# A change to a kernel

A Trainium2 kernel in Tile. Each change is traced through the code before it is run; then its result is given, and at the end why.

## The inputs

From the reference program:

~~~python
kernel_name = 'mk_macaron_d1_jaxref_r8_122c66'
~~~

The reference program's inputs, by name, type and shape:

~~~text
L0_attn_x: float32 [4, 512, 512]
L0_attn_Wq: float32 [512, 4096]
L0_attn_Wk: float32 [512, 1024]
L0_attn_Wv: float32 [512, 1024]
L0_attn_Wo: float32 [4096, 512]
L0_attn_bo: float32 [512]
L0_ffn_Wq: float32 [64, 512]
L0_ffn_Wr: float32 [48, 64]
L0_ffn_aux_keys: float32 [128, 64]
L0_ffn_aux_values: float32 [128, 512]
L0_ffn_Wvd: float32 [32, 512]
L0_ffn_Wvu: float32 [512, 32]
L0_ffn_Wu1: float32 [128, 512]
L0_ffn_bu1: float32 [128]
L0_ffn_Wu2: float32 [1, 128]
L0_ffn_bu2: float32 [1]
L0_ffn_gate_w1: float32 []
L0_ffn_gate_bias: float32 []
L0_ffn_log_rel: float32 [128]
~~~

## The kernel

This version passes the check below.

~~~python
import math
from contextlib import ExitStack
import numpy as np
import concourse.bass as bass
import concourse.tile as tile
from concourse import mybir
from concourse.masks import make_identity
from concourse._compat import with_exitstack
F32 = mybir.dt.float32
F32R = mybir.dt.float32r
AF = mybir.ActivationFunctionType
ALU = mybir.AluOpType
AX = mybir.AxisListType
P = 128
B, T, C = 4, 512, 512
H, G, D = 32, 8, 128
REP = H // G
NT = B * T // P
TPB = T // P
NCH = C // P
BOT, RDIM, NSLOT, VB = 64, 48, 128, 32
EPS = 1e-5
NEG = -3.0e38
BIG = 3.0e38
FCW = NCH * (BOT + P) + 3 * P + NSLOT + 2 * BOT + RDIM + 3
GELU_C = 2.0 * math.sqrt(2.0 / math.pi)
QK = D ** -0.5
@with_exitstack
def block_kernel(ctx: ExitStack, tc: tile.TileContext, a: dict, out: bass.AP):
    nc = tc.nc
    V, S, PL, PE, SY = nc.vector, nc.scalar, nc.gpsimd, nc.tensor, nc.sync
    cp = ctx.enter_context(tc.tile_pool(name="cp", bufs=1))
    sp = ctx.enter_context(tc.tile_pool(name="sp", bufs=2))
    pp = ctx.enter_context(tc.tile_pool(name="pp", bufs=2, space=bass.MemoryType.PSUM))
    dp = ctx.enter_context(tc.tile_pool(name="dp", bufs=1, space=bass.MemoryType.DRAM))
    S.preload_act_table_set("natural_log_exp_and_others")
    def ps(tag, bufs, name):
        return pp.tile([P, 512], F32, tag=tag, bufs=bufs, name=name)
    def ps_proj(name):
        return ps("pj", 2, name)
    def ps_t(name):
        return ps("pt", 2, name)
    def const(name, shape, src=None, dt=F32):
        t = cp.tile(shape, dt, tag=name, name=name)
        if src is not None:
            SY.dma_start(t, src)
        return t
    acc = {}
    def acc_tile(t):
        acc[t] = sp.tile([P, C], F32, tag="acc", bufs=9, name=f"acc{t}")
        return acc[t]
    x_ap = a["x"]
    def xrow(ap, t):
        return ap[t * P : (t + 1) * P, :]
    ident = const("ident", [P, P])
    make_identity(nc, ident)
    mv1 = const("mv1", [P, NT, 2])
    negm1 = const("negm1", [P, NT])
    r1 = const("r1", [P, NT])
    nv1 = const("nv1", [P, NT])
    ln1 = const("ln1", [P, NT])
    gt1 = const("gt1", [P, NT])
    mv3 = const("mv3", [P, NT, 2])
    r3 = const("r3", [P, NT])
    nv3 = const("nv3", [P, NT])
    ln3 = const("ln3", [P, NT])
    gt3 = const("gt3", [P, NT])
    ls1 = const("ls1", [P, NT])
    ls3 = const("ls3", [P, NT])
    def bn(x_tile, mv):
        st = sp.tile([P, 6], F32, tag="st6", bufs=3, name="st6")
        V.bn_stats(st, x_tile)
        V.bn_aggr(mv, st)
    def rstd(var, mean, r, negm, k):
        ve = sp.tile([P, k], F32, tag="ve", bufs=2, name="ve")
        y = sp.tile([P, k], F32, tag="yy", bufs=2, name="yy")
        w = sp.tile([P, k], F32, tag="yw", bufs=2, name="yw")
        V.tensor_scalar_add(ve, var, EPS)
        S.activation(y, ve, AF.Ln)
        S.activation(y, y, AF.Exp, scale=-0.5)
        V.tensor_mul(w, y, y)
        V.tensor_mul(w, w, ve)
        V.tensor_scalar(w, w, -0.5, 1.5, ALU.mult, ALU.add)
        V.tensor_mul(r, y, w)
        V.tensor_scalar_mul(negm, mean, -1.0)
    def stats1(t, k):
        s = slice(t, t + k)
        rstd(mv1[:, s, 1], mv1[:, s, 0], r1[:, s], negm1[:, s], k)
    for t in range(TPB):
        SY.dma_start(acc_tile(t), xrow(x_ap, t))
        bn(acc[t], mv1[:, t, :])
    stats1(0, TPB)
    fc = const("fc", [P, FCW], a["fc"])
    off = [0]
    def part(n, rows=P):
        off[0] += n
        return fc[:rows, off[0] - n : off[0]]
    fw = part(NCH * 192).rearrange("p (c f) -> p c f", c=NCH)
    lr, bu1, wu2 = part(NSLOT), part(P), part(P)
    kt, wr, wrt = part(NSLOT), part(2 * BOT, RDIM), part(RDIM, BOT)
    nbu2, ngw1, ngb = part(1), part(1), part(1)
    for t in range(TPB, 2 * TPB):
        SY.dma_start(acc_tile(t), xrow(x_ap, t))
        bn(acc[t], mv1[:, t, :])
    for t in range(2 * TPB, NT, 2):
        tag, bufs = ("tt", 3) if t < NT - 2 else ("qq", 4)
        xt = sp.tile([P, 2, C], F32, tag=tag, bufs=bufs, name=f"xs{t}")
        SY.dma_start(xt, x_ap[t * P : (t + 2) * P, :].rearrange("(u p) c -> p u c", p=P))
        for u in range(2):
            bn(xt[:, u, :], mv1[:, t + u, :])
    stats1(TPB, NT - TPB)
    for c_ in (nbu2, ngw1, ngb):
        V.tensor_scalar_mul(c_, c_, -1.0)
    ones = const("ones", [P, P])
    V.memset(ones, 1.0 / (B * T))
    gm = const("gm", [P, 2, 2 * NSLOT], None, F32R)
    p0 = ps_t("p_rk")
    PE.matmul(p0[:RDIM, :NSLOT], wrt, kt[:BOT], start=True, stop=True)
    rkt = sp.tile([P, NSLOT], F32, tag="f1", bufs=6, name="rkt")
    V.tensor_copy(rkt[:RDIM], p0[:RDIM, :NSLOT])
    p1 = ps_t("p_g")
    PE.matmul(p1[:, :NSLOT], wr, rkt[:RDIM], start=True, stop=True)
    gs = sp.tile([P, 2 * NSLOT], F32, tag="f1", bufs=6, name="gs")
    V.tensor_scalar_mul(gs[:, :NSLOT], p1[:, :NSLOT], 1.0 / math.sqrt(RDIM))
    V.tensor_scalar_mul(gs[:, NSLOT:], kt, 1.0 / math.sqrt(BOT))
    V.tensor_copy(gm[:, 0, :], gs)
    V.tensor_sub(gm[:, 1, :], gs, gm[:, 0, :].bitcast(F32))
    avt = sp.tile([P, NCH, P], F32, tag="rt", bufs=5, name="avt")
    wvd = sp.tile([P, NCH, P], F32, tag="rt", bufs=5, name="wvd")
    wvu = sp.tile([P, C], F32, tag="rt", bufs=5, name="wvu")
    SY.dma_start(avt, a["avt"])
    SY.dma_start(wvd, a["wvd"])
    SY.dma_start(wvu, a["wvu"])
    cos = const("cos", [P, T], a["cos"])
    sin = const("sin", [P, T], a["sin"])
    mask = const("mask", [P, T], a["mask"])
    v2 = kt
    ws = const("ws", [P, C], None, F32R)
    def late_consts():
        p2 = ps("po", 1, "p_v2")
        for c in range(NCH):
            PE.matmul(p2[:, :P], avt[:, c, :], wvd[:, c, :], start=(c == 0), stop=(c == NCH - 1))
        V.tensor_copy(v2, p2[:, :P])
        S.mul(wvu, wvu, 0.5)
        S.copy(ws, wvu)
        for q in (32, 96):
            PL.tensor_sub(ws[q : q + 32], wvu[q : q + 32], ws[q : q + 32].bitcast(F32))
    zst = {}
    MAIN = dict(h=("h", 4), ht=("ht", 1), f=("f1", 6), p=("pt", 2), j=("pj", 2))
    SIDE = dict(h=("h", 4), ht=("qq", 4), f=("pb", 8), p=("psc", 2), j=("pj", 2))
    def ffn_front(ts_, xs, negm, r, lcols, lsum, tags=MAIN):
        nm = f"{ts_[0]}"
        U = len(ts_)
        def fp(k, what):
            return ps(*tags[k], f"p{what}{nm}")
        def ft(what):
            return sp.tile([P, U, P], F32, tag=tags["f"][0], bufs=tags["f"][1], name=f"{what}{nm}")
        pj = fp("j", "fp")
        for u in range(U):
            h = sp.tile([P, C], F32, tag=tags["h"][0], bufs=tags["h"][1], name=f"h{nm}{u}")
            PL.tensor_scalar(h, xs[u], negm[:, u : u + 1], r[:, u : u + 1], ALU.add, ALU.mult)
            pt = fp("p", f"ht{u}")
            for c in range(NCH):
                PE.transpose(pt[:, c * P : (c + 1) * P], h[:, c * P : (c + 1) * P], ident)
            ht = sp.tile([P, NCH, P], F32, tag=tags["ht"][0], bufs=tags["ht"][1], name=f"ht{nm}{u}")
            S.copy(ht.rearrange("p c t -> p (c t)"), pt)
            for c in range(NCH):
                PE.matmul(
                    pj[:, u * 192 : u * 192 + 192],
                    ht[:, c, :],
                    fw[:, c, :],
                    start=(c == 0),
                    stop=(c == NCH - 1),
                )
        ab = sp.tile([P, 2, U], F32, tag="ab", bufs=4, name=f"ab{nm}")
        V.tensor_scalar(ab[:, 0, :], r, 0.5, 1.0, ALU.mult, ALU.add)
        V.scalar_tensor_tensor(ab[:, 1, :], r, 0.5, negm, ALU.mult, ALU.mult)
        for u in range(U):
            S.activation(
                xs[u], xs[u], AF.Identity, scale=ab[:, 0, u : u + 1], bias=ab[:, 1, u : u + 1]
            )
        pjv = pj[:, : U * 192].rearrange("p (u f) -> p u f", u=U)
        q = ft("fq")
        S.copy(
            q.rearrange("p u (e d) -> p u e d", e=2),
            pjv[:, :, :BOT].unsqueeze(2).broadcast_to([P, U, 2, BOT]),
        )
        xg = ft("xg")
        V.tensor_add(xg, pjv[:, :, BOT:], bu1.unsqueeze(1).broadcast_to([P, U, P]))
        yield
        pq = fp("p", "q")
        for u in range(U):
            PE.transpose(pq[:, u * P : (u + 1) * P], q[:, u, :], ident)
        qt = sp.tile([P, U, P], F32R, tag=tags["f"][0], bufs=tags["f"][1], name=f"qt{nm}")
        pqv = pq[:, : U * P].rearrange("p (u t) -> p u t", u=U)
        S.copy(qt, pqv)
        V.tensor_sub(qt[64:128], pqv[64:128], qt[64:128].bitcast(F32))
        pr = fp("p", "r")
        for u in range(U):
            o = pr[:, u * 256 : (u + 1) * 256]
            PE.matmul(o, qt[:, u, :], gm[:, 0, :], start=True, stop=False)
            PE.matmul(o, qt[:, u, :], gm[:, 1, :], start=False, stop=True)
        prv = pr[:, : U * 256].rearrange("p (u a n) -> p u a n", u=U, a=2)
        lrb = lr.unsqueeze(1).broadcast_to([P, U, NSLOT])
        rs, at_, rp = ft("rs"), ft("at"), ft("rp")
        V.tensor_add(rs, prv[:, :, 0, :], lrb)
        V.tensor_add(at_, prv[:, :, 1, :], lrb)
        m8 = sp.tile([P, U, 8], F32, tag="m8", bufs=2, name=f"m8{nm}")
        for u in range(U):
            V.max(m8[:, u, :], rs[:, u, :])
            V.match_replace(rp[:, u, :], m8[:, u, :], rs[:, u, :], NEG)
        V.tensor_tensor(rp, rp, rs, ALU.is_equal)
        V.scalar_tensor_tensor(rp, rp, NEG, at_, ALU.mult, ALU.add)
        mx = sp.tile([P, U], F32, tag="mx", bufs=3, name=f"mx{nm}")
        V.tensor_reduce(mx, rp, AX.X, ALU.max, negate=True)
        for u in range(U):
            S.activation(
                rp[:, u, :], rp[:, u, :], AF.Exp, bias=mx[:, u : u + 1], accum_out=lsum[:, u : u + 1]
            )
        yield
        g1 = ft("g1")
        S.activation(g1, xg, AF.Square)
        PL.tensor_scalar(g1, g1, 0.044715, 1.0, ALU.mult, ALU.add)
        PL.tensor_mul(g1, g1, xg)
        V.tensor_scalar_max(g1, g1, -27.0)
        S.activation(g1, g1, AF.Exp, scale=-GELU_C)
        PL.tensor_mul(xg, xg, wu2.unsqueeze(1).broadcast_to([P, U, P]))
        S.activation(g1, g1, AF.Ln, bias=1.0)
        S.activation(g1, g1, AF.Exp, scale=-1.0)
        for u in range(U):
            V.tensor_tensor_reduce(
                out=g1[:, u, :],
                in0=g1[:, u, :],
                in1=xg[:, u, :],
                scale=1.0,
                scalar=0.0,
                op0=ALU.mult,
                op1=ALU.add,
                accum_out=lcols[:, u : u + 1],
            )
        return rp
    def ffn_mid(ts_, rp, g, keep, tags=MAIN):
        nm = f"{ts_[0]}"
        U = len(ts_)
        def fp(k, what):
            return ps(*tags[k], f"p{what}{nm}")
        if g is not None:
            for u in range(U):
                V.tensor_scalar_mul(rp[:, u, :], rp[:, u, :], g[:, u : u + 1])
        pw = fp("p", "w")
        for u in range(U):
            PE.transpose(pw[:, u * P : (u + 1) * P], rp[:, u, :], ident)
        wt = sp.tile([P, U * P], F32, tag=tags["f"][0], bufs=tags["f"][1], name=f"wt{nm}")
        S.copy(wt, pw[:, : U * P])
        pz = fp("p", "z")
        PE.matmul(pz[:, : U * P], v2, wt, start=True, stop=True)
        if keep:
            z = cp.tile([P, U * P], F32R, tag=f"z{nm}", name=f"z{nm}")
        else:
            z = sp.tile([P, U * P], F32R, tag="zt", bufs=2, name=f"zt{nm}")
        S.copy(z, pz[:, : U * P])
        V.tensor_sub(z[64:128], pz[64:128, : U * P], z[64:128].bitcast(F32))
        for u, t in enumerate(ts_):
            zst[t] = z[:, u * P : (u + 1) * P]
        return z
    def logvar(var, r, nv):
        vh = sp.tile([P, NT], F32, tag="lv0", bufs=1, name="vh")
        w = sp.tile([P, NT], F32, tag="lv1", bufs=1, name="lvw")
        d = sp.tile([P, NT], F32, tag="lv2", bufs=1, name="lvd")
        e = sp.tile([P, NT], F32, tag="lv3", bufs=1, name="lve")
        V.tensor_mul(vh, r, r)
        V.tensor_mul(vh, vh, var)
        V.tensor_scalar_add(w, vh, 1.0)
        V.tensor_scalar_add(d, w, -1.0)
        S.activation(w, w, AF.Ln)
        V.tensor_scalar(e, d, 0.0, None, ALU.is_equal)
        V.tensor_scalar_max(d, d, 1e-30)
        V.reciprocal(d, d)
        V.tensor_mul(d, d, w)
        V.tensor_add(d, d, e)
        V.tensor_mul(d, d, vh)
        s = sp.tile([P, 1], F32, tag="lvs", bufs=1, name="lvs")
        V.tensor_reduce(s, d, AX.X, ALU.add)
        pm = ps("py", 1, "pmean")
        PE.matmul(pm[:, :1], ones, s, start=True, stop=True)
        V.tensor_scalar_add(s, pm[:, :1], 1e-6)
        V.reciprocal(s, s)
        V.tensor_scalar(d, d, s, 0.5, ALU.mult, ALU.mult)
        V.tensor_scalar(nv, d, -0.5, 1.0 / 1.5, ALU.add, ALU.mult)
    def gate(lcols, nv, lsum, g, k):
        e = sp.tile([P, k], F32, tag="ge", bufs=2, name="ge")
        li = sp.tile([P, k], F32, tag="gl", bufs=2, name="gl")
        V.reciprocal(li, lsum)
        V.tensor_scalar(e, lcols, nbu2, -80.0, ALU.subtract, ALU.max)
        S.activation(e, e, AF.Exp, scale=-1.0)
        V.tensor_scalar_add(e, e, 1.0)
        V.reciprocal(e, e)
        V.scalar_tensor_tensor(e, e, 2.5 / 1.5, nv, ALU.mult, ALU.add)
        V.tensor_scalar(e, e, 0.0, 1.0, ALU.max, ALU.min)
        V.tensor_scalar(e, e, ngw1, ngb, ALU.mult, ALU.add)
        V.tensor_scalar_min(e, e, 80.0)
        S.activation(e, e, AF.Exp)
        V.tensor_scalar_add(e, e, 1.0)
        V.reciprocal(e, e)
        V.scalar_tensor_tensor(e, e, 0.05, e, ALU.is_ge, ALU.mult)
        V.tensor_mul(g, e, li)
    def ffn_back(t, xt, gcol=None, tag=("pt", 2), split=False):
        po = ps(*tag, f"pfo{t}")
        PE.matmul(po, zst[t], ws, start=True, stop=True)
        if split:
            y = sp.tile([P, C], F32, tag="h", bufs=4, name=f"fy{t}")
            S.activation(y, po, AF.Copy, scale=gcol)
            PL.tensor_add(xt, y, xt)
        elif gcol is None:
            V.tensor_add(xt, po, xt)
        else:
            V.scalar_tensor_tensor(xt, po, gcol, xt, ALU.mult, ALU.add)
    xh, xl = {}, {}
    rr2 = const("rr2", [P, NT, 2])
    mv2 = const("mv2", [P, NT, 2])
    def ln2_rstd(t, k):
        c = slice(t, t + k)
        rstd(mv2[:, c, 1], mv2[:, c, 0], rr2[:, c, 0], rr2[:, c, 1], k)
    def ln2(t):
        xt = acc[t]
        rr = rr2[:, t, :]
        h = sp.tile([P, C], F32, tag="h", bufs=4, name=f"xn{t}")
        PL.tensor_scalar(h, xt, rr[:, 1:2], rr[:, 0:1], ALU.add, ALU.mult)
        k = t // 2
        if t % 2 == 0:
            xh[k] = sp.tile([P, NCH, 256], F32R, tag="xh", bufs=4, name=f"xh{k}")
            xl[k] = sp.tile([P, NCH, 256], F32R, tag="xl_", bufs=4, name=f"xl{k}")
        pt = ps_t(f"pxt{t}")
        for c in range(NCH):
            PE.transpose(pt[:, c * P : (c + 1) * P], h[:, c * P : (c + 1) * P], ident)
        pv = pt.rearrange("p (c t) -> p c t", c=NCH)
        o = (t % 2) * P
        S.copy(xh[k][:, :, o : o + P], pv)
        V.tensor_sub(xl[k][:, :, o : o + P], pv, xh[k][:, :, o : o + P].bitcast(F32))
    runs = [(0, (0,))] + [(g, (0, 1)) for g in range(1, G)]
    runs += [(0, (1, 2, 3))] + [(g, (2, 3)) for g in range(1, G)]
    units, first = [], []
    for w, (g, bs) in enumerate(runs):
        first.append(len(units))
        for b in bs:
            last = w == len(runs) - 1 and b == B - 1
            units += [(w, g, b, i) for i in ((3, 2, 1, 0) if last else range(TPB))]
    n_units = len(units)
    def add_bo(*ts_):
        bo = sp.tile([P, C], F32, tag="h", bufs=4, name=f"bo{ts_[0]}")
        SY.dma_start(bo, a["bo"].partition_broadcast(P))
        for t in ts_:
            PL.tensor_add(acc[t], acc[t], bo)
    raw, W = {}, {}
    SLOTS = dict(kv=("wkv", 2), q=("wq", 4), o=("wo", 4))
    def fetch_w(w, kind, r, tag=("wraw", 1)):
        g = runs[w][0]
        n = 2 * g if kind == "kv" else g * REP + r
        raw[w, kind, r] = sp.tile([P, 2, 512], F32, tag=tag[0], bufs=tag[1], name=f"raw{kind}{w}_{r}")
        SY.dma_start(raw[w, kind, r], a["w" + kind][n : n + 2].rearrange("r p c -> p r c"))
    def split_w(w, kind, r):
        tag, bufs = SLOTS[kind]
        src = raw.pop((w, kind, r))
        for u in range(2):
            t = sp.tile([P, 2, 512], F32R, tag=tag, bufs=bufs, name=f"w{kind}{w}_{r + u}")
            S.copy(t[:, 0, :], src[:, u, :])
            PL.tensor_sub(t[:, 1, :], src[:, u, :], t[:, 0, :].bitcast(F32))
            W[w, kind, r + u] = t
    def proj(dst, w, k):
        for c in range(NCH):
            wh = w[:, 0, c * P : (c + 1) * P]
            wl = w[:, 1, c * P : (c + 1) * P]
            PE.matmul(dst, wh, xh[k][:, c, :], start=(c == 0), stop=False)
            PE.matmul(dst, wh, xl[k][:, c, :], start=False, stop=False)
            PE.matmul(dst, wl, xh[k][:, c, :], start=False, stop=(c == NCH - 1))
    def rope(pq, ct, st, shape, hi, lo, name):
        n = pq.shape[1]
        t1 = sp.tile([P, 512], F32, tag="rt", bufs=5, name=f"t1{name}")[:, :n]
        rr = sp.tile([P, 512], F32, tag="rt", bufs=5, name=f"rr{name}")[:, :n]
        def v(x, o=0, k=P):
            x = x[o : o + k]
            return x.rearrange("p (u t) -> p u t", u=shape) if shape > 1 else x
        def tb(x, o=0, k=P):
            x = x[o : o + k]
            return x.unsqueeze(1).broadcast_to([k, shape, n // shape]) if shape > 1 else x
        V.tensor_mul(v(t1), v(pq), tb(ct))
        V.tensor_mul(v(rr, 0, 64), v(pq, 64, 64), tb(st, 64, 64))
        V.tensor_mul(v(rr, 64, 64), v(pq, 0, 64), tb(st, 0, 64))
        PL.tensor_add(rr, rr, t1)
        S.copy(hi, rr)
        PL.tensor_sub(lo, rr, hi.bitcast(F32))
        return rr
    KV = {}
    QQ = {}
    def kv_proj(hf, g, b, pairs=(0, 1)):
        nm = f"{hf}_{g}_{b}_{pairs[0]}"
        n = 256 * len(pairs)
        c = slice(pairs[0] * 256, pairs[0] * 256 + n)
        if pairs[0] == 0:
            kk = sp.tile([P, 2, 512], F32R, tag="kk", bufs=2, name=f"kk{nm}")
            vv = sp.tile([P, 2, 512], F32R, tag="vv", bufs=2, name=f"vv{nm}")
        else:
            kk, vv, kr = KV[(g, b)]
        pk = ps_proj(f"pk{nm}")
        for u, p in enumerate(pairs):
            proj(pk[:, u * 256 : (u + 1) * 256], W[hf, "kv", 0], b * 2 + p)
        rr = rope(pk[:, :n], cos[:, c], sin[:, c], 1, kk[:, 0, c], kk[:, 1, c], f"k{nm}")
        pv = ps_proj(f"pv{nm}")
        for u, p in enumerate(pairs):
            proj(pv[:, u * 256 : (u + 1) * 256], W[hf, "kv", 1], b * 2 + p)
        vt = sp.tile([P, 512], F32, tag="rt", bufs=5, name=f"vt{nm}")
        S.copy(vt[:, :n], pv[:, :n])
        pt = ps_t(f"pvt{nm}")
        for j in range(n // P):
            PE.transpose(pt[:, j * P : (j + 1) * P], vt[:, j * P : (j + 1) * P], ident)
        S.copy(vv[:, 0, c], pt[:, :n])
        V.tensor_sub(vv[:, 1, c], pt[:, :n], vv[:, 0, c].bitcast(F32))
        if pairs[0] == 0:
            KV[(g, b)] = (kk, vv, rr)
    def q_proj(hf, g, b, p):
        nm = f"{hf}_{g}_{b}_{p}"
        qs = []
        for u in range(2):
            pq = ps_proj(f"pq{nm}_{u}")
            for w in range(2):
                proj(pq[:, w * 256 : (w + 1) * 256], W[hf, "q", 2 * u + w], b * 2 + p)
            qq = sp.tile([P, 2, 512], F32R, tag="qq", bufs=4, name=f"qq{nm}_{u}")
            rr = rope(
                pq,
                cos[:, p * 256 : (p + 1) * 256],
                sin[:, p * 256 : (p + 1) * 256],
                2,
                qq[:, 0, :],
                qq[:, 1, :],
                f"q{nm}_{u}",
            )
            qs.append((qq, rr))
        QQ[(g, b, p)] = qs
    PP = {}
    def part_a(hf, g, b, i):
        kk, vv, kr = KV[(g, b)]
        n = (i + 1) * P
        pr = []
        for r in range(REP):
            qq, rr = QQ[(g, b, i // 2)][r // 2]
            o = (r % 2) * 256 + (i % 2) * P
            s = ps("psc", 2, f"s{hf}{g}{b}{i}{r}")
            if i == 0:
                PE.matmul(s[:, :n], rr[:, o : o + P], kr[:, :n], start=True, stop=True)
            else:
                PE.matmul(s[:, :n], qq[:, 0, o : o + P], kk[:, 0, :n], start=True, stop=False)
                PE.matmul(s[:, :n], qq[:, 0, o : o + P], kk[:, 1, :n], start=False, stop=False)
                PE.matmul(s[:, :n], qq[:, 1, o : o + P], kk[:, 0, :n], start=False, stop=True)
            pb = sp.tile([P, 512], F32, tag="pb", bufs=8, name=f"pb{hf}{g}{b}{i}{r}")
            mx = sp.tile([P, 2], F32, tag="amx", bufs=6, name=f"mx{hf}{g}{b}{i}{r}")
            V.tensor_tensor_reduce(
                out=pb[:, :n],
                in0=s[:, :n],
                in1=mask[:, T - n :],
                scale=-QK,
                scalar=BIG,
                op0=ALU.add,
                op1=ALU.min,
                accum_out=mx[:, 0:1],
            )
            S.activation(
                pb[:, :n], pb[:, :n], AF.Exp, scale=-1.0, bias=mx[:, 0:1], accum_out=mx[:, 1:2]
            )
            V.reciprocal(mx[:, 1:2], mx[:, 1:2])
            PL.tensor_scalar(pb[:, :n], pb[:, :n], mx[:, 1:2], 1.0, ALU.mult, ALU.mult)
            pr.append(pb)
        PP[(g, b, i)] = pr
    def part_b(hf, g, b, i):
        kk, vv, kr = KV[(g, b)]
        pr = PP.pop((g, b, i))
        nm = f"{hf}{g}{b}{i}"
        po = ps("po", 1, f"po{nm}")
        for j in range(i + 1):
            pt = ps_t(f"ppt{nm}{j}")
            for r in range(REP):
                PE.transpose(pt[:, r * P : (r + 1) * P], pr[r][:, j * P : (j + 1) * P], ident)
            tt = sp.tile([P, 2, 512], F32R, tag="tt", bufs=3, name=f"tt{nm}{j}")
            S.copy(tt[:, 0, :], pt)
            V.tensor_sub(tt[:, 1, :], pt, tt[:, 0, :].bitcast(F32))
            vh = vv[:, 0, j * P : (j + 1) * P]
            vl = vv[:, 1, j * P : (j + 1) * P]
            PE.matmul(po, vh, tt[:, 0, :], start=(j == 0), stop=False)
            PE.matmul(po, vl, tt[:, 0, :], start=False, stop=False)
            PE.matmul(po, vh, tt[:, 1, :], start=False, stop=(j == i))
        ot = sp.tile([P, 2, 512], F32R, tag="ot", bufs=1, name=f"ot{nm}")
        S.copy(ot[:, 0, :], po)
        V.tensor_sub(ot[:, 1, :], po, ot[:, 0, :].bitcast(F32))
        return ot
    def part_c(hf, g, b, i, ot):
        py = ps("py", 1, f"py{hf}{g}{b}{i}")
        for r in range(REP):
            w = W[hf, "o", r]
            oh = ot[:, 0, r * P : (r + 1) * P]
            ol = ot[:, 1, r * P : (r + 1) * P]
            PE.matmul(py, oh, w[:, 0, :], start=(r == 0), stop=False)
            PE.matmul(py, oh, w[:, 1, :], start=False, stop=False)
            PE.matmul(py, ol, w[:, 0, :], start=False, stop=(r == REP - 1))
        xt = acc[b * TPB + i]
        V.tensor_add(xt, py, xt)
    x1_d = dp.tile([B * T, C], F32, tag="x1d", name="x1d")
    z_d = dp.tile([P, 2 * TPB * P], F32, tag="zd", name="z_d")
    x2_d = dp.tile([2 * TPB * P, C], F32, tag="x2d", name="x2d")
    base_d = dp.tile([2 * TPB * P, C], F32, tag="based", name="based")
    def ffn1_front(t0, xs, tags=MAIN):
        c = slice(t0, t0 + 2)
        return ffn_front((t0, t0 + 1), xs, negm1[:, c], r1[:, c], ln1[:, c], ls1[:, c], tags)
    def ffn1_gate(t0, k):
        c = slice(t0, t0 + k)
        gate(ln1[:, c], nv1[:, c], ls1[:, c], gt1[:, c], k)
    def ffn1_rest(t0, rp):
        ffn1_gate(t0, 2)
        yield
        ffn_mid((t0, t0 + 1), rp, gt1[:, t0 : t0 + 2], False)
        yield
    def ffn1_acc(t0):
        ts_ = (t0, t0 + 1)
        rp = yield from ffn1_front(t0, [acc[t] for t in ts_])
        yield from ffn1_rest(t0, rp)
        for t in ts_:
            ffn_back(t, acc[t])
            bn(acc[t], mv2[:, t, :])
        ln2_rstd(t0, 2)
        yield
        for t in ts_:
            ln2(t)
        add_bo(*ts_)
    def ffn1_spill(t0):
        ts_ = (t0, t0 + 1)
        xs = []
        for t in ts_:
            xt = sp.tile([P, C], F32, tag="h", bufs=4, name=f"xf{t}")
            SY.dma_start(xt, xrow(x_ap, t))
            xs.append(xt)
        rp = yield from ffn1_front(t0, xs)
        yield from ffn1_rest(t0, rp)
        for t, xt in zip(ts_, xs):
            ffn_back(t, xt)
            bn(xt, mv2[:, t, :])
            SY.dma_start(xrow(x1_d, t), xt)
        ln2_rstd(t0, 2)
    def load_x1(t):
        xt = acc_tile(t)
        SY.dma_start(xt, xrow(x1_d, t))
        yield
        ln2(t)
        add_bo(t)
    col3 = {t: t for t in range(3 * TPB)}
    col3.update({14: 12, 15: 13, 13: 14, 12: 15})
    def ffn3(*ts_):
        xs = []
        for t in ts_:
            if t < 2 * TPB:
                xt = sp.tile([P, C], F32, tag="h", bufs=4, name=f"xg{t}")
                SY.dma_start(xt, xrow(x2_d, t))
            else:
                xt = acc[t]
            xs.append(xt)
            bn(xt, mv3[:, col3[t], :])
        k, t0 = len(ts_), ts_[0]
        c = slice(col3[t0], col3[t0] + k)
        nm = sp.tile([P, k], F32, tag="nm3", bufs=2, name=f"nm3{t0}")
        rstd(mv3[:, c, 1], mv3[:, c, 0], r3[:, c], nm, k)
        yield
        rp = yield from ffn_front(ts_, xs, nm, r3[:, c], ln3[:, c], ls3[:, c])
        yield
        z = ffn_mid(ts_, rp, None, t0 >= 3 * TPB)
        if t0 < 2 * TPB:
            SY.dma_start(z_d[:, t0 * P : (t0 + 2) * P], z.bitcast(F32))
            for u in range(2):
                SY.dma_start(xrow(base_d, t0 + u), xs[u])
    def together(tasks):
        got = [None] * len(tasks)
        live = dict(enumerate(tasks))
        while live:
            for k in list(live):
                try:
                    next(live[k])
                except StopIteration as e:
                    got[k] = e.value
                    del live[k]
        return got
    def pre(n):
        w, g, b, i = units[n]
        if n == 0:
            kv_proj(w, g, b, (0,))
        elif n == 2:
            kv_proj(w, g, b, (1,))
        elif n % 4 == 0:
            kv_proj(w, g, b)
        if n % 2 == 0:
            q_proj(w, g, b, i // 2)
    todo = {}
    def at(n, task):
        todo.setdefault(n, []).append(task)
    belt = [
        (first[w] + ahead, (w, kind, r))
        for w in range(len(runs))
        for ahead, kind, r in ((-5, "kv", 0), (-4, "q", 0), (-3, "q", 2), (-1, "o", 0), (-0.5, "o", 2))
    ]
    def split_next():
        split_w(*belt.pop(0)[1])
        if belt and belt[0][1] not in raw:
            fetch_w(*belt[0][1])
    half = n_units // 2
    for k in range(TPB):
        at(half - 9 + k, load_x1(2 * TPB + k))
        at(half - 4 + k, load_x1(3 * TPB + k))
        at(8 + 10 * k, ffn1_spill(2 * TPB + 2 * k))
        at(half + 8 + 12 * k, ffn3(2 * k, 2 * k + 1))
    for k in range(2):
        at(0, ffn1_acc(TPB + 2 * k))
        at(n_units - 7 + 2 * k, ffn3(2 * TPB + 2 * k, 2 * TPB + 2 * k + 1))
    at(n_units - 3, ffn3(14, 15))
    at(n_units - 2, ffn3(13))
    def start_pair(t0, tags, ptag):
        ts_ = (t0, t0 + 1)
        rp = yield from ffn1_front(t0, [acc[t] for t in ts_], tags)
        yield
        ffn_mid(ts_, rp, None, False, tags)
        ffn1_gate(t0, 2)
        yield
        for t in ts_:
            ffn_back(t, acc[t], gt1[:, t : t + 1], ptag)
            bn(acc[t], mv2[:, t, :])
        ln2_rstd(t0, 2)
        for t in ts_:
            ln2(t)
    one, two = start_pair(0, MAIN, ("pt", 2)), start_pair(2, SIDE, ("psc", 2))
    next(one)
    next(one)
    late_consts()
    for (_, key), tag in zip(belt, (("wraw", 1), ("tt", 3), ("tt", 3), ("tt", 3), ("ot", 1))):
        fetch_w(*key, tag)
    logvar(mv1[:, :, 1], r1, nv1)
    next(one)
    next(two)
    split_next()
    next(two)
    together([one])
    split_next()
    split_next()
    together([two])
    pre(0)
    part_a(*units[0])
    pre(1)
    add_bo(0, 1, 2, 3)
    split_next()
    live = []
    for n in range(n_units):
        if n + 2 < n_units:
            pre(n + 2)
        if n + 1 < n_units:
            part_a(*units[n + 1])
        if belt and belt[0][0] <= n - 0.5:
            split_next()
        ot = part_b(*units[n])
        part_c(*units[n], ot)
        w, g, b, i = units[n]
        if b < 2 and (g == 7 if b == 0 else w == 8):
            t = b * TPB + i
            SY.dma_start(xrow(x2_d, t), acc[t])
        live += todo.get(n, ())
        for task in list(live):
            try:
                next(task)
            except StopIteration:
                live.remove(task)
        while belt and belt[0][0] <= n:
            split_next()
    end = ffn3(12)
    next(end)
    together(live + [end])
    logvar(mv3[:, :, 1], r3, nv3)
    zr = sp.tile([P, 2 * TPB * P], F32, tag="tt", bufs=3, name="zr")
    SY.dma_start(zr, z_d)
    zz = sp.tile([P, 2 * TPB * P], F32R, tag="tt", bufs=3, name="zz")
    V.tensor_copy(zz, zr)
    for t in range(2 * TPB):
        acc[t] = sp.tile([P, C], F32, tag="pb", bufs=8, name=f"base{t}")
        SY.dma_start(acc[t], xrow(base_d, t))
        zst[t] = zz[:, t * P : (t + 1) * P]
    for c0, k in ((0, 12), (12, 2), (14, 2)):
        c = slice(c0, c0 + k)
        gate(ln3[:, c], nv3[:, c], ls3[:, c], gt3[:, c], k)
    order = sorted(range(NT), key=lambda t: col3[t])
    for n, t in enumerate(order):
        c = col3[t]
        tag = (("psc", 2), ("po", 1), ("psc", 2))[n % 3]
        ffn_back(t, acc[t], gt3[:, c : c + 1], tag, n % 3 == 1)
        SY.dma_start(xrow(out, t), acc[t])
def _tables():
    f = (np.float32(1.0) / np.power(
        np.float64(10000.0), (np.arange(0, D, 2, dtype=np.float32) / np.float32(D)).astype(np.float64)
    ).astype(np.float32)).astype(np.float32)
    ang = (np.arange(T, dtype=np.float32)[None, :] * f[:, None]).astype(np.float32).astype(np.float64)
    c, s = np.cos(ang).astype(np.float32), np.sin(ang).astype(np.float32)
    mask = np.zeros((P, T), np.float32)
    mask[:, T - P :] = np.where(np.arange(P)[None, :] <= np.arange(P)[:, None], 0.0, NEG)
    return np.concatenate([c, c]), np.concatenate([s, -s]), mask
def kernel(**inputs):
    import concourse.bacc as bacc
    from concourse.bass_utils import run_bass_kernel_spmd
    i = {k: np.asarray(v) for k, v in inputs.items()}
    perm = np.concatenate([np.arange(0, D, 2), np.arange(1, D, 2)])
    def heads(w, n, order):
        return w.reshape(NCH, P, n, D)[..., order].transpose(2, 1, 0, 3).reshape(n, P, NCH * D)
    def chunks(wt):
        return wt.reshape(NCH, P, wt.shape[1]).transpose(1, 0, 2)
    cos, sin, mask = _tables()
    fc = np.zeros((P, FCW), np.float32)
    off = 0
    for part in (
        np.concatenate([chunks(i["L0_ffn_Wq"].T), chunks(i["L0_ffn_Wu1"].T)], axis=2).reshape(P, -1),
        np.tile(i["L0_ffn_log_rel"].reshape(1, NSLOT), (P, 1)),
        np.tile(i["L0_ffn_bu1"].reshape(1, P), (P, 1)),
        np.tile(i["L0_ffn_Wu2"].reshape(1, P), (P, 1)),
        np.tile(i["L0_ffn_aux_keys"].T, (2, 1)),
        np.tile(i["L0_ffn_Wr"], (1, 2)),
        i["L0_ffn_Wr"].T,
        np.tile(i["L0_ffn_bu2"].reshape(1, 1), (P, 1)),
        np.tile(i["L0_ffn_gate_w1"].reshape(1, 1), (P, 1)),
        np.tile(i["L0_ffn_gate_bias"].reshape(1, 1), (P, 1)),
    ):
        fc[: part.shape[0], off : off + part.shape[1]] = part
        off += part.shape[1]
    arrays = {
        "x": i["L0_attn_x"].reshape(B * T, C),
        "wq": heads(i["L0_attn_Wq"], H, perm),
        "wkv": np.stack(
            [heads(i["L0_attn_Wk"], G, perm), heads(i["L0_attn_Wv"], G, np.arange(D))], axis=1
        ).reshape(2 * G, P, C),
        "wo": i["L0_attn_Wo"].reshape(H, P, C),
        "bo": i["L0_attn_bo"].reshape(C),
        "fc": fc,
        "avt": chunks(i["L0_ffn_aux_values"].T),
        "wvd": np.tile(chunks(i["L0_ffn_Wvd"].T), (1, 1, 4)),
        "wvu": np.tile(i["L0_ffn_Wvu"].T, (4, 1)),
        "cos": cos,
        "sin": sin,
        "mask": mask,
    }
    nc = bacc.Bacc("TRN2", target_bir_lowering=False, num_devices=1)
    feed, aps = {}, {}
    for name, arr in arrays.items():
        arr = np.ascontiguousarray(arr)
        feed[f"in_{name}_dram"] = arr
        aps[name] = nc.dram_tensor(
            f"in_{name}_dram", arr.shape, mybir.dt.from_np(arr.dtype), kind="ExternalInput"
        ).ap()
    out = nc.dram_tensor("out_0_dram", (B * T, C), F32, kind="ExternalOutput").ap()
    with tile.TileContext(nc, schedule_with_timeline_sim=True) as tc:
        block_kernel(tc, aps, out)
    r = run_bass_kernel_spmd(nc, [feed], core_ids=[0])
    return r.results[0]["out_0_dram"].reshape(B, T, C)
~~~

## The check

Each version is built for the chip and then run in the instruction-level simulator with its race detector on. The run must end, and the outputs must be finite and agree with the reference within bounds. A version can fail by a data race, a semaphore race, a deadlock, NaN or inf, wrong values, a read of memory that it has not written, or a refusal by the build. The simulator fills memory that was never written with NaN and refuses most reads of bytes that still belong to an earlier tile. Tile gives a tile its slot at its first write; tiles of one tag take their slots in the order in which the code first writes them, while other ready work may be reordered; a deadlock over slots is found when the kernel is built.

## Change 1, to the kernel above

~~~diff
--- before.py
+++ after.py
@@ -672,6 +672,16 @@
                 live.remove(task)
         while belt and belt[0][0] <= n:
             split_next()
+    t16 = sp.tile([P, 2, 512], mybir.dt.float16, tag='ht', bufs=1, name='t16')
+    V.tensor_copy(t16[:, 0, :], acc[14])
+    V.tensor_sub(t16[:, 1, :], acc[14], t16[:, 0, :])
+    t17 = sp.tile([P, 8, P], mybir.dt.float16, tag='ht', bufs=1, name='t17')
+    SY.dma_start(t17, t16.rearrange('p a b -> p (a b)'), transpose=True)
+    pt17 = ps_t('pt17')
+    PE.matmul(pt17, t17[:, 0, :], t17[:, 0:4, :].rearrange('p a b -> p (a b)'), start=True, stop=True)
+    V.scalar_tensor_tensor(t17[:, 0:4, :].rearrange('p a b -> p (a b)'), pt17, r1[:, 0:1], acc[14], ALU.mult, ALU.subtract)
+    S.activation(t17[:, 0:4, :].rearrange('p a b -> p (a b)'), pt17, AF.Copy, scale=r1[:, 0:1])
+    PL.scalar_tensor_tensor(t17[:, 0:4, :].rearrange('p a b -> p (a b)'), acc[14], r1[:, 0:1], acc[13], ALU.mult, ALU.subtract)
     end = ffn3(12)
     next(end)
     together(live + [end])
~~~

### Trace

1. The diff has one hunk, placed after the `for n in range(n_units)` loop and before `end = ffn3(12)`.
   - `t16`: fp16 [128, 2, 512], pool `sp`, tag `ht`, `bufs=1`. VectorE writes it twice, from `acc[14]`.
   - `t17`: fp16 [128, 8, 128], also tag `ht`, `bufs=1`. A transposing DMA on SY fills it from `t16`.
   - `pt17`: a PSUM tile of tag `pt`, bufs 2. One fp16 matmul writes it.
   - Three writes into `t17[:, 0:4, :]` follow, from VectorE, ScalarE and GpSimd, reading `pt17`, `r1`, `acc[14]` and `acc[13]`.

2. Names and bytes. `acc[14]` and `acc[13]` come from `at(half - 4 + k, load_x1(3 * TPB + k))`, which calls `acc_tile(t)` and then `SY.dma_start(xt, xrow(x1_d, t))`. For k=1 and k=2 these run at half-3 and half-2, long before the loop ends. `r1[:, 0:1]` is written by `stats1(0, TPB)`. All the f32 sources exist and have been written. Does the hunk alter values that the output needs? It only reads `acc` and `r1` and writes its own tiles, so `ffn3(14, 15)` still sees its data. This closes on the destinations, which are `t16`, `t17` and `pt17` only.

3. Space. An existing `ht` tile in `ffn_front` is `[P, NCH, P]` F32: 4 × 128 × 4 = 2048 bytes per partition. `t16` is 2 × 512 × 2 = 2048 bytes and `t17` is 8 × 128 × 2 = 2048 bytes. The tag does not grow. It has one slot, because `MAIN` says `ht=("ht", 1)` and both new calls repeat `bufs=1`.

4. Operand legality.
   - The DMA is issued from SY with a 2-byte dtype, 128 partitions and an SBUF destination. The Trainium skill's DMA page makes the plain transpose HWDGE-only, 2-byte, with partitions in multiples of 16, and this fits. The source [128, 1024] becomes eight 128 × 128 blocks, the shape of `t17`.
   - The matmul has a stationary operand of 128 columns and a moving operand of 512 columns, both fp16. Its f32 output is 2048 bytes, one bank.
   - `V.scalar_tensor_tensor` has a single PSUM tensor input, and `S.activation` reads PSUM. The `PL` instruction names only `t17`, `acc` and `r1`, all in SBUF, so GpSimd does not touch PSUM.
   - The fp16 outputs go to SBUF, so the 4-byte PSUM write rule does not apply. No accumulator output is asked for.
   - Whether GpSimd has this exact form is something the Trainium skill does not say. No printed line refuses it.

5. Slot life in tag `ht`, in write order. The last earlier `ht` tile is from an `ffn_front` run by a loop task. Its readers are the matmuls into `pj`, which follow immediately in the same piece before the first `yield`, so it can be released. Next comes `t16`, which takes the only slot at `V.tensor_copy(t16[:, 0, :], acc[14])`. The `tensor_sub` then fills its second half and reads the first half, already written, which Tile orders.

6. Next is `t17`. Its first write is `SY.dma_start(t17, t16.rearrange('p a b -> p (a b)'), transpose=True)`. Can the DMA get a slot? The tag has one, held by `t16`. `t16` is given up only after all of its accessors, and the last accessor is this same DMA, which reads it. So the DMA needs a slot that is freed only after the DMA has run. A second slot would break the circle, but `bufs=1` gives none, and no other instruction can release `t16`. The order of other ready work does not matter. The cycle is one instruction long and holds on every schedule.

7. Remaining places. A later `ht` tile, from `end = ffn3(12)` via `ffn_front`, queues behind `t17` in the tag and is stuck with it. Would a second transpose stream corrupt data? This is the only transposing DMA in the kernel, so no. `pt17` has one writer and two readers on different engines, VectorE and ScalarE, in one bank. Their writes to the same `t17` bytes are ordered by Tile, and same-bank accesses are serialized. The GpSimd write is ordered after them by the overlap on `t17`. No race arises.

8. Weighing. The values, operands and space raise no fault that the printed lines show. An unusual operand form being refused while instructions are recorded remains a small possibility. The certain fault is the transposing DMA reading `t16` while claiming the single `ht` slot for `t17`. The forecast is a slot deadlock, found when the kernel is built.

Verdict before the run: it deadlocks (chance of passing: 3 in 100).

### Result

The version was refused by the build.

~~~text
ValueError: I-20162: Engine Pool is invalid for TensorScalarPtr instruction. Must be DVE. A scalar_tensor_tensor runs only on the Vector engine (DVE), and the compiler refuses the program. Use nc.vector.scalar_tensor_tensor
  line 767, in kernel: block_kernel(tc, aps, out)
  line 684, in block_kernel: PL.scalar_tensor_tensor(t17[:, 0:4, :].rearrange('p a b -> p (a b)'), acc[14], r1[:, 0:1], acc[13], ALU.mult, ALU.subtract)
~~~

## Trying a fix

The message refuses a Pool instruction: TensorScalarPtr at line 684, called from line 767, must be on DVE. The line is the change's `PL.scalar_tensor_tensor(...)`, where `PL` is `nc.gpsimd`. Step 4 cleared its operands but left open whether GpSimd has the form, so the trace missed this. Every other `scalar_tensor_tensor` printed uses `V`. The refusal comes while instructions are recorded, before slots are assigned, so the circle in steps 5 and 6 is likely still waiting: the DMA that first writes `t17` needs the one `ht` slot, which `t16` holds until that DMA has read it. A repair can supply VectorE for the last write and another slot for `t17`. Tag `rt` has five 2048-byte slots, its earlier users are done by loop end, and no later tile uses it.

~~~diff
--- before.py
+++ after.py
@@ -676,5 +676,5 @@
     V.tensor_copy(t16[:, 0, :], acc[14])
     V.tensor_sub(t16[:, 1, :], acc[14], t16[:, 0, :])
-    t17 = sp.tile([P, 8, P], mybir.dt.float16, tag='ht', bufs=1, name='t17')
+    t17 = sp.tile([P, 8, P], mybir.dt.float16, tag='rt', bufs=5, name='t17')
     SY.dma_start(t17, t16.rearrange('p a b -> p (a b)'), transpose=True)
     pt17 = ps_t('pt17')
@@ -682,5 +682,5 @@
     V.scalar_tensor_tensor(t17[:, 0:4, :].rearrange('p a b -> p (a b)'), pt17, r1[:, 0:1], acc[14], ALU.mult, ALU.subtract)
     S.activation(t17[:, 0:4, :].rearrange('p a b -> p (a b)'), pt17, AF.Copy, scale=r1[:, 0:1])
-    PL.scalar_tensor_tensor(t17[:, 0:4, :].rearrange('p a b -> p (a b)'), acc[14], r1[:, 0:1], acc[13], ALU.mult, ALU.subtract)
+    V.scalar_tensor_tensor(t17[:, 0:4, :].rearrange('p a b -> p (a b)'), acc[14], r1[:, 0:1], acc[13], ALU.mult, ALU.subtract)
     end = ffn3(12)
     next(end)
~~~

VectorE takes the same operands: f32 inputs in SBUF and an fp16 output. `t17` needs 8 × 128 × 2 = 2048 bytes, exactly an `rt` slot, so the space total stays the same. The DMA can then run while `t16` keeps `ht`, and afterwards `ht` is free for `ffn3(12)`. Nothing feeds back into the output. The remaining risk is the transposing DMA's three-dimensional destination, which was recorded but not yet built or simulated; it is judged small. Chance of passing: 86 in 100.

The patched version passed the check.

The run confirms that the patched version builds and passes the check; it was not run on a chip. The patch cures the refusal. It gives up the change's third engine: the last write moves from GpSimd to VectorE. `PL.tensor_scalar` followed by `PL.tensor_sub` might keep it on GpSimd, untested. Both edits ran together, so no run shows alone that `t17` needed to leave `ht`; moving `t16` to `rt` instead would also break that circle.

## Why change 1 failed

The rule comes from the message: the builder accepts a `scalar_tensor_tensor` only on the Vector engine, whatever its operands. Before the change nothing on `PL` had that form; its compute calls are `tensor_scalar`, `tensor_sub`, `tensor_add` and `tensor_mul`. The rule of the slot fault, which no run showed alone, is that a tile's first write cannot read the tile whose only slot it needs.

On a chip. The build refuses this version, so no program exists and nothing reaches a chip.

The trace in hindsight. Step 4 stopped short. It left open whether GpSimd has "this exact form", and step 8 then called refusal "a small possibility". Operands, memory and dtypes were checked, but the existence of the operation on that engine was not. The printed code gave a hint: `scalar_tensor_tensor` appears five times in the kernel before the change, always on `V`, while `PL` carries only simpler forms. That is a warning sign and not a proof; the builder's engine rule decides.

Step 8's forecast of a slot deadlock is not what the build reported: it ranked by certainty without ranking by time. The engine check fired when the line was recorded; a slot cycle is found later, in scheduling. Even with both faults certain, the refusal comes first.

Steps 5 and 6 stand as a reading of the code. The patched version does not have the circle they describe, since `t17` sits in tag `rt`.

To carry over. The build takes a `scalar_tensor_tensor` on VectorE only. When a change puts an operation on an engine, check that the engine has the operation as well as that the operands are legal. A refusal at the recorded call comes before a slot deadlock, which is found only when scheduling begins.
